# A change to a kernel

A Trainium2 kernel in Tile for eight cores. Each change is traced through the code before it is run; then its result is given, and at the end why.

## The inputs

From the reference program:

~~~python
kernel_name = 'mk_xattn_seq_d2_seqx_r2_f21963'
~~~

The reference program's inputs, by name, type and shape, before any split over the cores:

~~~text
x: bfloat16 [4, 1024, 512]
ctx_1024: bfloat16 [4, 1024, 512]
L0_xattn_Wq: bfloat16 [512, 512]
L0_xattn_bq: bfloat16 [512]
L0_xattn_Wk: bfloat16 [512, 512]
L0_xattn_bk: bfloat16 [512]
L0_xattn_Wv: bfloat16 [512, 512]
L0_xattn_bv: bfloat16 [512]
L0_xattn_Wo: bfloat16 [512, 512]
L0_xattn_bo: bfloat16 [512]
L0_xattn_gamma: bfloat16 [512]
L0_xattn_beta: bfloat16 [512]
L1_xattn_gamma: bfloat16 [512]
L1_xattn_beta: bfloat16 [512]
~~~

## The kernel

This version passes the check below.

~~~python
from concourse import bass, mybir
from concourse.masks import make_identity
from concourse.replica_groups import get_cc_xor_peer_info
BF = mybir.dt.bfloat16
FH = mybir.dt.float16
F32 = mybir.dt.float32
AF = mybir.ActivationFunctionType
ALU = mybir.AluOpType
ET = mybir.EngineType
SCALE = 1.0 / (32.0 ** 0.5)
def input_shard_spec():
    tok = (("core_a", "core_b"), "hbm", None)
    return {"x": tok, "ctx_1024": tok}
def kernel(tc, ins, outs):
    nc = tc.nc
    out = outs[0].rearrange("b s d -> (b s) d")
    out_r = out.rearrange("(r t p) d -> p r t d", r=8, p=128)
    x_in = ins["x"].rearrange("o (t p) d -> p (o t) d", p=128)
    c_in = ins["ctx_1024"].rearrange("o (t p) d -> p (o t) d", p=128)
    W = {k: ins["L0_xattn_W" + k].rearrange("(t p) d -> p t d", p=128) for k in "qkvo"}
    with (
        tc.sbuf_pool(name="cst", bufs=1) as cst,
        tc.sbuf_pool(name="pp", bufs=20) as pp,
        tc.sbuf_pool(name="wk", bufs=2) as wk,
        tc.psum_pool(name="ps_s", bufs=3) as ps_s,
        tc.psum_pool(name="ps_o", bufs=1) as ps_o,
        tc.psum_pool(name="ps_m", bufs=1) as ps_m,
    ):
        def c(shape, dt, name):
            return cst.tile(shape, dt, name=name)
        xn = c([128, 4, 512], BF, "xn")
        cn = c([128, 4, 512], BF, "cn")
        wn = {k: c([128, 4, 512], BF, "wn" + k) for k in "qkvo"}
        wT = {k: c([128, 4, 512], BF, "wT" + k) for k in "qkvo"}
        xT = c([128, 4, 512], BF, "xT")
        cT = c([128, 4, 512], BF, "cT")
        QT = [c([128, 512], FH, f"QT{i}") for i in range(4)]
        KA = [c([128, 512], FH, f"KA{i}") for i in range(4)]
        KB = [c([128, 512], FH, f"KB{i}") for i in range(4)]
        V0 = c([128, 4, 16, 33], BF, "V0")
        V1 = c([128, 4, 16, 33], BF, "V1")
        KV0 = c([128, 4, 512], BF, "KV0")
        KV1 = c([128, 4, 512], BF, "KV1")
        ks0 = c([128, 512], F32, "ks0")
        ks1 = c([128, 512], F32, "ks1")
        bqk = c([8, 128], BF, "bqk")
        bT = c([128, 8], F32, "bT")
        rows = {n: c([128, 512], BF, "r_" + n) for n in ("bv", "bo", "g0", "b0", "g1", "b1")}
        xb = c([128, 4, 512], F32, "xb")
        ident = c([128, 128], BF, "ident")
        idh = c([128, 128], FH, "idh")
        ones = c([128, 128], BF, "ones")
        ek = c([128, 4, 512], F32, "ek")
        khi = c([128, 4, 512], BF, "khi")
        klo = c([128, 4, 512], BF, "klo")
        fin = c([128, 4, 512], BF, "fin")
        gat = [c([128, 7, 512], BF, f"gat{i}") for i in range(4)]
        eps = c([128, 1], F32, "eps")
        mhalf = c([128, 1], F32, "mhalf")
        OT = c([128, 4, 4, 128], FH, "OT")
        coll = tc.collective(replica_groups=[list(range(8))],
                             shared_outs=[k[:] for k in KB] + [V1[:], KV1[:], ks1[:]] + [g[:] for g in gat],
                             sems=9)
        with coll as cc, tc.manual_schedule(engines={ET.Activation, ET.Pool, ET.SP}):
            s_k0, s_k, s_v, s_kv = cc.sems[0:4]
            s_out = cc.sems[4:8]
            sp, ac = nc.sync.dma_start, nc.scalar.dma_start
            sp(out=wn["k"][:, 0:1, :], in_=W["k"][:, 0:1, :])
            ac(out=cn[:, 0:2, :], in_=c_in[:, 0:2, :])
            sp(out=wn["q"][:, 0:1, :], in_=W["q"][:, 0:1, :])
            ac(out=bqk[0:4, :], in_=ins["L0_xattn_bq"].rearrange("(a p) -> a p", p=128))
            ac(out=bqk[4:8, :], in_=ins["L0_xattn_bk"].rearrange("(a p) -> a p", p=128))
            sp(out=xn[:, 0:2, :], in_=x_in[:, 0:2, :])
            sp(out=cn[:, 2:4, :], in_=c_in[:, 2:4, :])
            sp(out=wn["v"][:], in_=W["v"])
            sp(out=xn[:, 2:4, :], in_=x_in[:, 2:4, :])
            sp(out=rows["bv"][:], in_=ins["L0_xattn_bv"][:].partition_broadcast(128))
            sp(out=wn["k"][:, 1:4, :], in_=W["k"][:, 1:4, :])
            sp(out=wn["q"][:, 1:4, :], in_=W["q"][:, 1:4, :])
            sp(out=wn["o"][:], in_=W["o"])
            for n, k in (("bo", "L0_xattn_bo"), ("g0", "L0_xattn_gamma"), ("b0", "L0_xattn_beta"),
                         ("g1", "L1_xattn_gamma"), ("b1", "L1_xattn_beta")):
                sp(out=rows[n][:], in_=ins[k][:].partition_broadcast(128))
            make_identity(nc, ident[:])
            nc.gpsimd.tensor_scalar(out=idh[:], in0=ident[:], scalar1=1.0, scalar2=0.0, op0=ALU.mult, op1=ALU.add)
            nc.gpsimd.memset(ones[:], 1.0)
            nc.gpsimd.memset(V0[:, :, :, 32:33], 1.0)
            nc.gpsimd.memset(eps[:], 1e-5)
            nc.gpsimd.memset(mhalf[:], -0.5)
            pools = {"s": ps_s, "o": ps_o, "m": ps_m}
            def copy(e, o, i):
                (nc.vector.tensor_copy if e == "v" else nc.scalar.copy)(o, i)
            def trans(dst, src, t0, t1, e, pl="m"):
                n = (t1 - t0) * 128
                p = pools[pl].tile([128, 4, n], BF, name="tr", tag=pl)
                for t in range(t0, t1):
                    for dc in range(4):
                        nc.tensor.transpose(p[:, dc, (t - t0) * 128:(t - t0 + 1) * 128],
                                            src[:, t, dc * 128:(dc + 1) * 128], ident[:])
                copy(e, dst[:, :, t0 * 128:t1 * 128], p[:])
            def projT(dst, w, src, hg, c0, c1, e, pl="m"):
                bcol = hg + (4 if w == "k" else 0)
                p = pools[pl].tile([128, c1 - c0], F32, name="pj", tag=pl)
                for dc in range(4):
                    nc.tensor.matmul(p[:], lhsT=wT[w][:, dc, hg * 128:(hg + 1) * 128],
                                     rhs=src[:, dc, c0:c1], start=dc == 0, stop=dc == 3)
                if e == "v":
                    nc.vector.tensor_scalar(out=dst[hg][:, c0:c1], in0=p[:], scalar1=bT[:, bcol:bcol + 1],
                                            scalar2=None, op0=ALU.add)
                else:
                    nc.scalar.activation(out=dst[hg][:, c0:c1], in_=p[:], func=AF.Identity,
                                         bias=bT[:, bcol:bcol + 1], scale=1.0)
            def projV(kt, pl):
                p = pools[pl].tile([128, 512], F32, name="pv", tag=pl)
                for dc in range(4):
                    nc.tensor.matmul(p[:], lhsT=cT[:, dc, kt * 128:(kt + 1) * 128], rhs=wT["v"][:, dc, :],
                                     start=dc == 0, stop=dc == 3)
                nc.vector.tensor_tensor(out=V0[:, kt, :, 0:32], in0=p[:].rearrange("p (h d) -> p h d", d=32),
                                        in1=rows["bv"][:].rearrange("p (h d) -> p h d", d=32), op=ALU.add)
            def pair_send(sem, pairs):
                for arm in tc.SwitchCoreId([ET.Pool], n=256):
                    peer = get_cc_xor_peer_info(arm.logical, 1, node_id_4=arm.node_id_4)
                    for dst, src in pairs:
                        cc.remote_dma(dst, src, remote_sem=sem, pid=peer.peer_pid,
                                      routing_id=peer.peer_routing_id, dma_engine_mask=peer.peer_dma_mask)
                cc.wait_inc(sem, 16 * len(pairs), acquire=[d for d, _ in pairs])
            def kv(dc):
                p = ps_m.tile([128, 512], F32, name="pkv", tag="m")
                for kt in range(4):
                    nc.tensor.matmul(p[:], lhsT=khi[:, kt, dc * 128:(dc + 1) * 128], rhs=cn[:, kt, :],
                                     start=kt == 0, stop=kt == 3)
                nc.vector.tensor_copy(KV0[:, dc, :], p[:])
            def ksum():
                p = ps_m.tile([128, 512], F32, name="pks", tag="m")
                for i, kk in enumerate((khi, klo)):
                    for kt in range(4):
                        nc.tensor.matmul(p[:], lhsT=ones[:], rhs=kk[:, kt, :], start=i == 0 and kt == 0,
                                         stop=i == 1 and kt == 3)
                nc.vector.tensor_copy(ks0[:], p[:])
            def kvsend():
                pair_send(s_kv, [(KV1[:], KV0[:]), (ks1[:], ks0[:])])
                nc.gpsimd.tensor_tensor(out=ks0[:], in0=ks0[:], in1=ks1[:], op=ALU.add)
                nc.gpsimd.tensor_tensor(out=KV0[:], in0=KV0[:], in1=KV1[:], op=ALU.add)
            def kphi_a(t0, t1):
                nc.scalar.activation(out=ek[:, t0:t1], in_=cn[:, t0:t1], func=AF.Exp)
            def kphi_b(t):
                nc.vector.tensor_scalar(out=ek[:, t], in0=ek[:, t], scalar1=1.0, scalar2=1.0,
                                        op0=ALU.min, op1=ALU.subtract)
                nc.vector.tensor_tensor(out=ek[:, t], in0=ek[:, t], in1=cn[:, t], op=ALU.max)
                nc.vector.tensor_copy(khi[:, t], ek[:, t])
                nc.gpsimd.tensor_tensor(out=klo[:, t], in0=ek[:, t], in1=khi[:, t], op=ALU.subtract)
            def xbias():
                for t in range(4):
                    nc.gpsimd.tensor_tensor(out=xb[:, t], in0=xn[:, t], in1=rows["bo"][:], op=ALU.add)
            A, B = 0, 1
            steps = []
            def add(hg, q0, nq, side, kts):
                steps.append((hg, q0, nq, [(side, k) for k in kts]))
            for q0 in (0, 256):
                add(0, q0, 256, A, (0, 1)), add(0, q0, 256, A, (2, 3))
            for q0 in (0, 256):
                add(0, q0, 256, B, (0, 1)), add(0, q0, 256, B, (2, 3))
            for hg in (1, 2, 3):
                for s in (A, B):
                    add(hg, 0, 256, s, (0, 1)), add(hg, 0, 256, s, (2, 3))
            for q0 in (256, 384):
                for hg in (1, 2, 3):
                    add(hg, q0, 128, A, (0, 1, 2, 3)), add(hg, q0, 128, B, (0, 1, 2, 3))
            NS = len(steps)
            Stile, Ptile = {}, {}
            def emitS(n):
                hg, q0, nq, ks_ = steps[n]
                Stile[n] = [ps_s.tile([128, 2, len(ks_), nq], F32, name="S", tag="s") for _ in range(2)]
                for ki, (side, kt) in enumerate(ks_):
                    K = (KA, KB)[side][hg]
                    for h in range(4):
                        r = h * 32
                        nc.tensor.matmul(Stile[n][h // 2][:, h % 2, ki, :],
                                         lhsT=K[r:r + 32, kt * 128:(kt + 1) * 128],
                                         rhs=QT[hg][r:r + 32, q0:q0 + nq],
                                         start=True, stop=True, tile_position=(r, 0))
            def emitE(n):
                hg, q0, nq, ks_ = steps[n]
                Ptile[n] = []
                for i in range(2):
                    P = pp.tile([128, 2, len(ks_), nq], BF, name="P")
                    nc.scalar.activation(out=P[:], in_=Stile[n][i][:], func=AF.Exp, scale=SCALE)
                    Ptile[n].append(P)
            Ot = {}
            def emitAV(n, first, last):
                hg, q0, nq, ks_ = steps[n]
                nqt = nq // 128
                if first:
                    Ot[0] = ps_o.tile([128, nqt, 4, 33], F32, name="O", tag="o")
                O = Ot[0]
                st = first
                for h in range(4):
                    for ki, (side, kt) in enumerate(ks_):
                        for qt in range(nqt):
                            nc.tensor.matmul(O[:, qt, h, :],
                                             lhsT=Ptile[n][h // 2][:, h % 2, ki, qt * 128:(qt + 1) * 128],
                                             rhs=(V0, V1)[side][:, kt, hg * 4 + h, :], start=st,
                                             stop=last and ki == len(ks_) - 1, skip_group_check=True)
                            st = False
                if last:
                    rc = wk.tile([128, nqt, 4, 1], F32, name="rc", tag=f"rc{nqt}")
                    On = wk.tile([128, nqt, 4, 32], FH, name="On", tag=f"On{nqt}")
                    nc.vector.reciprocal(rc[:], O[:, :, :, 32:33])
                    nc.vector.tensor_tensor(out=On[:], in0=O[:, :, :, 0:32],
                                            in1=rc[:].broadcast_to([128, nqt, 4, 32]), op=ALU.mult)
                    return (hg, q0 // 128, nqt, On)
            def emitOT(a, pl="m"):
                hg, t0, nqt, On = a
                pt = pools[pl].tile([128, nqt, 128], FH, name="pt", tag=pl)
                for qt in range(nqt):
                    nc.tensor.transpose(pt[:, qt, :], On[:, qt].rearrange("p h d -> p (h d)"), idh[:])
                nc.vector.tensor_copy(OT[:, hg, t0:t0 + nqt], pt[:])
            def ln_tail(y, o, g, b):
                st = wk.tile([128, 6], F32, name="st")
                mv = wk.tile([128, 2], F32, name="mv")
                rs = wk.tile([128, 1], F32, name="rs")
                nc.vector.bn_stats(st[:], y)
                nc.vector.bn_aggr(mv[:], st[:])
                nc.gpsimd.tensor_tensor(out=rs[:], in0=mv[:, 1:2], in1=eps[:], op=ALU.add)
                nc.gpsimd.tensor_tensor(out=rs[:], in0=rs[:], in1=mhalf[:], op=ALU.pow)
                nc.vector.scalar_tensor_tensor(out=y, in0=y, scalar=mv[:, 0:1], in1=rows[g][:],
                                               op0=ALU.subtract, op1=ALU.mult)
                nc.vector.scalar_tensor_tensor(out=o, in0=y, scalar=rs[:], in1=rows[b][:],
                                               op0=ALU.mult, op1=ALU.add)
            T = {}
            def tail1(t, pl="m"):
                p = pools[pl].tile([128, 512], F32, name="po", tag=pl)
                for hg in range(4):
                    nc.tensor.matmul(p[:], lhsT=OT[:, hg, t], rhs=wT["o"][:, hg, :], start=hg == 0, stop=hg == 3)
                y = wk.tile([128, 512], F32, name="y")
                nc.vector.tensor_tensor(out=y[:], in0=p[:], in1=xb[:, t], op=ALU.add)
                x1 = wk.tile([128, 512], F32, name="x1")
                ln_tail(y[:], x1[:], "g0", "b0")
                T[t] = x1
            def tail2(t):
                x1 = T[t]
                eq = wk.tile([128, 512], F32, name="eq")
                nc.scalar.activation(out=eq[:], in_=x1[:], func=AF.Exp)
                nc.vector.tensor_scalar(out=eq[:], in0=eq[:], scalar1=1.0, scalar2=1.0,
                                        op0=ALU.min, op1=ALU.subtract)
                nc.vector.tensor_tensor(out=eq[:], in0=eq[:], in1=x1[:], op=ALU.max)
                qb = wk.tile([128, 512], BF, name="qb")
                nc.vector.tensor_copy(qb[:], eq[:])
                T[t, "e"] = eq
                T[t, "q"] = qb
            def tail3(t, pl="m", ol="m"):
                x1, eq, qb = T[t], T[t, "e"], T[t, "q"]
                px = pools[pl].tile([128, 4, 128], BF, name="px", tag=pl)
                for dc in range(4):
                    nc.tensor.transpose(px[:, dc], qb[:, dc * 128:(dc + 1) * 128], ident[:])
                x1T = wk.tile([128, 4, 128], BF, name="x1T")
                nc.vector.tensor_copy(x1T[:], px[:])
                pa = pools[ol].tile([128, 512], F32, name="pa", tag=ol)
                for dc in range(4):
                    nc.tensor.matmul(pa[:], lhsT=x1T[:, dc], rhs=KV0[:, dc, :], start=dc == 0, stop=dc == 3)
                z = wk.tile([128, 2], F32, name="z")
                nc.vector.scalar_tensor_tensor(out=eq[:], in0=eq[:], scalar=1.0, in1=ks0[:],
                                               op0=ALU.mult, op1=ALU.mult, accum_out=z[:, 0:1])
                nc.vector.tensor_scalar(out=z[:, 1:2], in0=z[:, 0:1], scalar1=1e-6, scalar2=None, op0=ALU.add)
                nc.vector.reciprocal(z[:, 0:1], z[:, 1:2])
                y2 = wk.tile([128, 512], F32, name="y2", tag="y")
                nc.vector.scalar_tensor_tensor(out=y2[:], in0=pa[:], scalar=z[:, 0:1], in1=x1[:],
                                               op0=ALU.mult, op1=ALU.add)
                ln_tail(y2[:], fin[:, t], "g1", "b1")
            def tail_send(t):
                for arm in tc.SwitchCoreId([ET.Pool, ET.SP], n=256):
                    r = arm.logical % 8
                    if r:
                        peer = get_cc_xor_peer_info(arm.logical, r, node_id_4=arm.node_id_4)
                        cc.remote_dma(gat[t][:, r - 1], fin[:, t], remote_sem=s_out[t], pid=peer.peer_pid,
                                      routing_id=peer.peer_routing_id, dma_engine_mask=peer.peer_dma_mask)
                    else:
                        inc = 0
                        for k in range(1, 8):
                            pr = get_cc_xor_peer_info(arm.logical + k, k, node_id_4=arm.node_id_4)
                            inc += bin(pr.peer_dma_mask).count("1")
                        cc.wait_inc(s_out[t], inc, acquire=[gat[t][:]])
                        nc.sync.dma_start(out=out[t * 128:(t + 1) * 128, :], in_=fin[:, t])
                        nc.sync.dma_start(out=out_r[:, 1:8, t, :], in_=gat[t][:])
            trans(wT["k"], wn["k"], 0, 1, "v", "m")
            trans(cT, cn, 0, 2, "v", "s")
            kphi_a(0, 2)
            trans(wT["q"], wn["q"], 0, 1, "a", "o")
            trans(xT, xn, 0, 2, "v", "s")
            pb = ps_m.tile([128, 8], BF, name="pb", tag="m")
            nc.tensor.transpose(pb[:], bqk[:], ident[0:8, 0:8])
            nc.vector.tensor_copy(bT[:], pb[:])
            projT(KA, "k", cT, 0, 0, 256, "v", "s")
            projT(QT, "q", xT, 0, 0, 256, "a", "o")
            trans(cT, cn, 2, 4, "v", "m")
            emitS(0)
            kphi_a(2, 4)
            fill = {n: [] for n in range(NS + 8)}
            pre = {n: [] for n in range(NS + 8)}
            avs = {n: [] for n in range(NS + 8)}
            F = lambda n, f, *a, **k: fill[n].append(lambda: f(*a, **k))
            PR = lambda n, f, *a, **k: pre[n].append(lambda: f(*a, **k))
            PR(0, projT, KA, "k", cT, 0, 256, 512, "v", "o")
            items = [
                (trans, xT, xn, 2, 4, "v"),
                (projT, QT, "q", xT, 0, 256, 512, "v"),
                (trans, wT["v"], wn["v"], 0, 2, "v"),
                (trans, wT["v"], wn["v"], 2, 4, "v"),
                (projV, 0), (projV, 1), (projV, 2), (projV, 3),
                (trans, wT["k"], wn["k"], 1, 2, "v"),
                (trans, wT["q"], wn["q"], 1, 2, "v"),
                (trans, wT["k"], wn["k"], 2, 4, "v"),
                (projT, KA, "k", cT, 1, 0, 512, "v"),
                (projT, QT, "q", xT, 1, 0, 512, "v"),
                (projT, KA, "k", cT, 2, 0, 512, "v"),
                (projT, KA, "k", cT, 3, 0, 512, "v"),
                (trans, wT["q"], wn["q"], 2, 4, "v"),
                (projT, QT, "q", xT, 2, 0, 512, "v"),
                (projT, QT, "q", xT, 3, 0, 512, "v"),
            ]
            at = [0, 0, 1, 1, 1, 2, 2, 3, 3, 4, 4, 4, 5, 5, 6, 6, 7, 7]
            for i, (it, n) in enumerate(zip(items, at)):
                F(n, *it, "mo"[i % 2])
            F(0, pair_send, s_k0, [(KB[0][:], KA[0][:])])
            F(4, pair_send, s_v, [(V1[:], V0[:])])
            F(7, pair_send, s_k, [(KB[i][:], KA[i][:]) for i in (1, 2, 3)])
            for t in range(4):
                F(9 + t, kphi_b, t)
            F(9, xbias)
            F(9, trans, wT["o"], wn["o"], 0, 2, "v")
            F(10, trans, wT["o"], wn["o"], 2, 4, "v")
            for dc in range(4):
                F(14 + dc, kv, dc)
            F(18, ksum)
            F(18, kvsend)
            order = [[0, 1, 4, 5], [2, 3, 6, 7]] + [list(range(8 + 4 * i, 12 + 4 * i)) for i in range(3)] + \
                    [[20 + 2 * i, 21 + 2 * i] for i in range(6)]
            seq = [(n, i == 0, i == len(g) - 1) for g in order for i, n in enumerate(g)]
            slot = 8
            for n, f_, l_ in seq:
                slot = max(slot, n + 1)
                while len(avs[slot]) >= 2:
                    slot += 1
                avs[slot].append((n, f_, l_))
            pend = []
            F(22, tail1, 0), F(23, tail1, 1)
            F(24, tail2, 0), F(25, tail2, 1)
            F(25, tail3, 0), F(26, tail3, 1)
            F(27, tail_send, 0), F(27, tail_send, 1)
            F(28, tail1, 2), F(29, tail2, 2), F(31, tail3, 2), F(32, tail_send, 2)
            for n in range(NS + 2):
                if n < NS:
                    emitE(n)
                for f_ in pre[n]:
                    f_()
                if n + 1 < NS:
                    emitS(n + 1)
                for a in pend:
                    emitOT(a)
                pend = []
                for a in avs[n]:
                    r = emitAV(*a)
                    if r:
                        pend.append(r)
                for f_ in fill[n]:
                    f_()
            for a in pend:
                emitOT(a)
            tail1(3), tail2(3), tail3(3), tail_send(3)
~~~

## The check

Each version is built for the chip and then run in the instruction-level simulator with its race detector on. The run must end, and the outputs must be finite and agree with the reference within bounds. A version can fail by a data race, a semaphore race, a deadlock, NaN or inf, wrong values, a read of memory that it has not written, or a refusal by the build. The simulator fills memory that was never written with NaN and refuses most reads of bytes that still belong to an earlier tile. Tile gives a tile its slot at its first write; tiles of one tag take their slots in the order in which the code first writes them, while other ready work may be reordered; a deadlock over slots is found when the kernel is built.

## Change 1, to the kernel above

~~~diff
--- before.py
+++ after.py
@@ -50,9 +50,10 @@
         ident = c([128, 128], BF, "ident")
         idh = c([128, 128], FH, "idh")
         ones = c([128, 128], BF, "ones")
+        avg = c([128, 128], BF, "avg")
         ek = c([128, 4, 512], F32, "ek")
         khi = c([128, 4, 512], BF, "khi")
-        klo = c([128, 4, 512], BF, "klo")
+        khl = c([128, 2, 512], BF, "khl")
         fin = c([128, 4, 512], BF, "fin")
         gat = [c([128, 7, 512], BF, f"gat{i}") for i in range(4)]
         eps = c([128, 1], F32, "eps")
@@ -60,10 +61,10 @@
         OT = c([128, 4, 4, 128], FH, "OT")
         coll = tc.collective(replica_groups=[list(range(8))],
                              shared_outs=[k[:] for k in KB] + [V1[:], KV1[:], ks1[:]] + [g[:] for g in gat],
-                             sems=9)
+                             sems=10)
         with coll as cc, tc.manual_schedule(engines={ET.Activation, ET.Pool, ET.SP}):
-            s_k0, s_k, s_v, s_kv = cc.sems[0:4]
-            s_out = cc.sems[4:8]
+            s_k0, s_k, s_v, s_kv, s_k2, s_k3 = cc.sems[0:6]
+            s_out = cc.sems[6:10]
             sp, ac = nc.sync.dma_start, nc.scalar.dma_start
             sp(out=wn["k"][:, 0:1, :], in_=W["k"][:, 0:1, :])
             ac(out=cn[:, 0:2, :], in_=c_in[:, 0:2, :])
@@ -84,6 +85,7 @@
             make_identity(nc, ident[:])
             nc.gpsimd.tensor_scalar(out=idh[:], in0=ident[:], scalar1=1.0, scalar2=0.0, op0=ALU.mult, op1=ALU.add)
             nc.gpsimd.memset(ones[:], 1.0)
+            nc.gpsimd.memset(avg[:], 1.0 / 128)
             nc.gpsimd.memset(V0[:, :, :, 32:33], 1.0)
             nc.gpsimd.memset(eps[:], 1e-5)
             nc.gpsimd.memset(mhalf[:], -0.5)
@@ -132,10 +134,8 @@
                 nc.vector.tensor_copy(KV0[:, dc, :], p[:])
             def ksum():
                 p = ps_m.tile([128, 512], F32, name="pks", tag="m")
-                for i, kk in enumerate((khi, klo)):
-                    for kt in range(4):
-                        nc.tensor.matmul(p[:], lhsT=ones[:], rhs=kk[:, kt, :], start=i == 0 and kt == 0,
-                                         stop=i == 1 and kt == 3)
+                for i in range(2):
+                    nc.tensor.matmul(p[:], lhsT=ones[:], rhs=khl[:, i, :], start=i == 0, stop=i == 1)
                 nc.vector.tensor_copy(ks0[:], p[:])
             def kvsend():
                 pair_send(s_kv, [(KV1[:], KV0[:]), (ks1[:], ks0[:])])
@@ -144,11 +144,17 @@
             def kphi_a(t0, t1):
                 nc.scalar.activation(out=ek[:, t0:t1], in_=cn[:, t0:t1], func=AF.Exp)
             def kphi_b(t):
-                nc.vector.tensor_scalar(out=ek[:, t], in0=ek[:, t], scalar1=1.0, scalar2=1.0,
-                                        op0=ALU.min, op1=ALU.subtract)
-                nc.vector.tensor_tensor(out=ek[:, t], in0=ek[:, t], in1=cn[:, t], op=ALU.max)
-                nc.vector.tensor_copy(khi[:, t], ek[:, t])
-                nc.gpsimd.tensor_tensor(out=klo[:, t], in0=ek[:, t], in1=khi[:, t], op=ALU.subtract)
+                g = nc.gpsimd
+                g.tensor_scalar(out=ek[:, t], in0=ek[:, t], scalar1=1.0, scalar2=-1.0, op0=ALU.mult, op1=ALU.add)
+                g.tensor_scalar(out=khi[:, t], in0=cn[:, t], scalar1=0.0, scalar2=3.0e38, op0=ALU.max, op1=ALU.min)
+                g.tensor_tensor(out=ek[:, t], in0=ek[:, t], in1=khi[:, t], op=ALU.min)
+                g.tensor_scalar(out=khi[:, t], in0=ek[:, t], scalar1=1.0, scalar2=0.0, op0=ALU.mult, op1=ALU.add)
+                if t:
+                    g.tensor_tensor(out=ek[:, 0], in0=ek[:, 0], in1=ek[:, t], op=ALU.add)
+            def kphi_c():
+                g = nc.gpsimd
+                g.tensor_scalar(out=khl[:, 0], in0=ek[:, 0], scalar1=1.0, scalar2=0.0, op0=ALU.mult, op1=ALU.add)
+                g.tensor_tensor(out=khl[:, 1], in0=ek[:, 0], in1=khl[:, 0], op=ALU.subtract)
             def xbias():
                 for t in range(4):
                     nc.gpsimd.tensor_tensor(out=xb[:, t], in0=xn[:, t], in1=rows["bo"][:], op=ALU.add)
@@ -215,7 +221,7 @@
                 for qt in range(nqt):
                     nc.tensor.transpose(pt[:, qt, :], On[:, qt].rearrange("p h d -> p (h d)"), idh[:])
                 nc.vector.tensor_copy(OT[:, hg, t0:t0 + nqt], pt[:])
-            def ln_tail(y, o, g, b):
+            def ln_tail(y, o, g, b, pool):
                 st = wk.tile([128, 6], F32, name="st")
                 mv = wk.tile([128, 2], F32, name="mv")
                 rs = wk.tile([128, 1], F32, name="rs")
@@ -223,32 +229,51 @@
                 nc.vector.bn_aggr(mv[:], st[:])
                 nc.gpsimd.tensor_tensor(out=rs[:], in0=mv[:, 1:2], in1=eps[:], op=ALU.add)
                 nc.gpsimd.tensor_tensor(out=rs[:], in0=rs[:], in1=mhalf[:], op=ALU.pow)
-                nc.vector.scalar_tensor_tensor(out=y, in0=y, scalar=mv[:, 0:1], in1=rows[g][:],
-                                               op0=ALU.subtract, op1=ALU.mult)
-                nc.vector.scalar_tensor_tensor(out=o, in0=y, scalar=rs[:], in1=rows[b][:],
-                                               op0=ALU.mult, op1=ALU.add)
+                if pool:
+                    nb = wk.tile([128, 1], F32, name="nb")
+                    nc.gpsimd.tensor_scalar(out=nb[:], in0=mv[:, 0:1], scalar1=rs[:], scalar2=-1.0,
+                                            op0=ALU.mult, op1=ALU.mult)
+                    nc.gpsimd.tensor_scalar(out=y, in0=y, scalar1=rs[:], scalar2=nb[:], op0=ALU.mult, op1=ALU.add)
+                    nc.gpsimd.tensor_tensor(out=y, in0=y, in1=rows[g][:], op=ALU.mult)
+                    nc.gpsimd.tensor_tensor(out=o, in0=y, in1=rows[b][:], op=ALU.add)
+                else:
+                    u = wk.tile([128, 512], F32, name="y", tag="y")
+                    nc.vector.scalar_tensor_tensor(out=u[:], in0=y, scalar=mv[:, 0:1], in1=rows[g][:],
+                                                   op0=ALU.subtract, op1=ALU.mult)
+                    nc.vector.scalar_tensor_tensor(out=o, in0=u[:], scalar=rs[:], in1=rows[b][:],
+                                                   op0=ALU.mult, op1=ALU.add)
             T = {}
+            def po_mm(p, t, hg, start):
+                nc.tensor.matmul(p[:], lhsT=OT[:, hg, t], rhs=wT["o"][:, hg, :], start=start, stop=hg == 3,
+                                 skip_group_check=True)
+            def po_res(p, t):
+                nc.tensor.matmul(p[:], lhsT=avg[:], rhs=rows["bo"][:], start=True, stop=False, skip_group_check=True)
+                for dc in range(4):
+                    nc.tensor.matmul(p[:, dc * 128:(dc + 1) * 128], lhsT=xT[:, dc, t * 128:(t + 1) * 128],
+                                     rhs=ident[:], start=False, stop=False, skip_group_check=True)
             def tail1(t, pl="m"):
                 p = pools[pl].tile([128, 512], F32, name="po", tag=pl)
                 for hg in range(4):
-                    nc.tensor.matmul(p[:], lhsT=OT[:, hg, t], rhs=wT["o"][:, hg, :], start=hg == 0, stop=hg == 3)
+                    po_mm(p, t, hg, hg == 0)
                 y = wk.tile([128, 512], F32, name="y")
                 nc.vector.tensor_tensor(out=y[:], in0=p[:], in1=xb[:, t], op=ALU.add)
-                x1 = wk.tile([128, 512], F32, name="x1")
-                ln_tail(y[:], x1[:], "g0", "b0")
-                T[t] = x1
-            def tail2(t):
+                T[t] = wk.tile([128, 512], F32, name="x1")
+                ln_tail(y[:], T[t][:], "g0", "b0", True)
+            def tail2(t, last=False):
                 x1 = T[t]
                 eq = wk.tile([128, 512], F32, name="eq")
+                rl = wk.tile([128, 512], F32, name="rl")
+                qb = wk.tile([128, 512], BF, name="qb")
                 nc.scalar.activation(out=eq[:], in_=x1[:], func=AF.Exp)
-                nc.vector.tensor_scalar(out=eq[:], in0=eq[:], scalar1=1.0, scalar2=1.0,
-                                        op0=ALU.min, op1=ALU.subtract)
-                nc.vector.tensor_tensor(out=eq[:], in0=eq[:], in1=x1[:], op=ALU.max)
-                qb = wk.tile([128, 512], BF, name="qb")
-                nc.vector.tensor_copy(qb[:], eq[:])
+                nc.vector.tensor_scalar(out=rl[:], in0=x1[:], scalar1=0.0, scalar2=None, op0=ALU.max)
+                if last:
+                    nc.vector.scalar_tensor_tensor(out=qb[:], in0=eq[:], scalar=-1.0, in1=rl[:], op0=ALU.add, op1=ALU.min)
+                nc.vector.scalar_tensor_tensor(out=eq[:], in0=eq[:], scalar=-1.0, in1=rl[:], op0=ALU.add, op1=ALU.min)
+                if not last:
+                    nc.gpsimd.tensor_scalar(out=qb[:], in0=eq[:], scalar1=1.0, scalar2=0.0, op0=ALU.mult, op1=ALU.add)
                 T[t, "e"] = eq
                 T[t, "q"] = qb
-            def tail3(t, pl="m", ol="m"):
+            def tail3(t, pl="m", ol="m", pool=True):
                 x1, eq, qb = T[t], T[t, "e"], T[t, "q"]
                 px = pools[pl].tile([128, 4, 128], BF, name="px", tag=pl)
                 for dc in range(4):
@@ -266,7 +291,7 @@
                 y2 = wk.tile([128, 512], F32, name="y2", tag="y")
                 nc.vector.scalar_tensor_tensor(out=y2[:], in0=pa[:], scalar=z[:, 0:1], in1=x1[:],
                                                op0=ALU.mult, op1=ALU.add)
-                ln_tail(y2[:], fin[:, t], "g1", "b1")
+                ln_tail(y2[:], fin[:, t], "g1", "b1", pool)
             def tail_send(t):
                 for arm in tc.SwitchCoreId([ET.Pool, ET.SP], n=256):
                     r = arm.logical % 8
@@ -302,37 +327,39 @@
             PR = lambda n, f, *a, **k: pre[n].append(lambda: f(*a, **k))
             PR(0, projT, KA, "k", cT, 0, 256, 512, "v", "o")
             items = [
-                (trans, xT, xn, 2, 4, "v"),
-                (projT, QT, "q", xT, 0, 256, 512, "v"),
-                (trans, wT["v"], wn["v"], 0, 2, "v"),
-                (trans, wT["v"], wn["v"], 2, 4, "v"),
-                (projV, 0), (projV, 1), (projV, 2), (projV, 3),
-                (trans, wT["k"], wn["k"], 1, 2, "v"),
-                (trans, wT["q"], wn["q"], 1, 2, "v"),
-                (trans, wT["k"], wn["k"], 2, 4, "v"),
-                (projT, KA, "k", cT, 1, 0, 512, "v"),
-                (projT, QT, "q", xT, 1, 0, 512, "v"),
-                (projT, KA, "k", cT, 2, 0, 512, "v"),
-                (projT, KA, "k", cT, 3, 0, 512, "v"),
-                (trans, wT["q"], wn["q"], 2, 4, "v"),
-                (projT, QT, "q", xT, 2, 0, 512, "v"),
-                (projT, QT, "q", xT, 3, 0, 512, "v"),
+                (0, trans, xT, xn, 2, 4, "v"),
+                (0, projT, QT, "q", xT, 0, 256, 512, "v"),
+                (1, trans, wT["v"], wn["v"], 0, 2, "v"),
+                (1, trans, wT["v"], wn["v"], 2, 4, "v"),
+                (2, projV, 0), (2, projV, 1), (3, projV, 2), (3, projV, 3),
+                (4, trans, wT["k"], wn["k"], 1, 2, "v"),
+                (4, trans, wT["q"], wn["q"], 1, 2, "v"),
+                (5, projT, KA, "k", cT, 1, 0, 512, "v"),
+                (5, projT, QT, "q", xT, 1, 0, 512, "v"),
+                (6, trans, wT["k"], wn["k"], 2, 4, "v"),
+                (6, trans, wT["q"], wn["q"], 2, 4, "v"),
+                (7, projT, KA, "k", cT, 2, 0, 512, "v"),
             ]
-            at = [0, 0, 1, 1, 1, 2, 2, 3, 3, 4, 4, 4, 5, 5, 6, 6, 7, 7]
-            for i, (it, n) in enumerate(zip(items, at)):
-                F(n, *it, "mo"[i % 2])
-            F(0, pair_send, s_k0, [(KB[0][:], KA[0][:])])
+            for i, it in enumerate(items):
+                F(it[0], *it[1:], "mo"[i % 2])
+            F(9, projT, QT, "q", xT, 2, 0, 512, "v")
+            F(11, projT, KA, "k", cT, 3, 0, 512, "v")
+            F(13, projT, QT, "q", xT, 3, 0, 512, "v")
+            F(0, kphi_b, 0), F(0, kphi_b, 1)
+            F(1, pair_send, s_k0, [(KB[0][:], KA[0][:])])
+            F(1, kphi_b, 2), F(1, kphi_b, 3)
             F(4, pair_send, s_v, [(V1[:], V0[:])])
-            F(7, pair_send, s_k, [(KB[i][:], KA[i][:]) for i in (1, 2, 3)])
-            for t in range(4):
-                F(9 + t, kphi_b, t)
+            F(5, kphi_c)
+            F(6, pair_send, s_k, [(KB[1][:], KA[1][:])])
+            F(9, pair_send, s_k2, [(KB[2][:], KA[2][:])])
             F(9, xbias)
-            F(9, trans, wT["o"], wn["o"], 0, 2, "v")
-            F(10, trans, wT["o"], wn["o"], 2, 4, "v")
+            F(12, pair_send, s_k3, [(KB[3][:], KA[3][:])])
+            F(15, trans, wT["o"], wn["o"], 0, 2, "v")
+            F(16, trans, wT["o"], wn["o"], 2, 4, "v")
             for dc in range(4):
-                F(14 + dc, kv, dc)
-            F(18, ksum)
-            F(18, kvsend)
+                F(17 + dc, kv, dc)
+            F(20, ksum)
+            F(20, kvsend)
             order = [[0, 1, 4, 5], [2, 3, 6, 7]] + [list(range(8 + 4 * i, 12 + 4 * i)) for i in range(3)] + \
                     [[20 + 2 * i, 21 + 2 * i] for i in range(6)]
             seq = [(n, i == 0, i == len(g) - 1) for g in order for i, n in enumerate(g)]
@@ -343,18 +370,27 @@
                     slot += 1
                 avs[slot].append((n, f_, l_))
             pend = []
-            F(22, tail1, 0), F(23, tail1, 1)
-            F(24, tail2, 0), F(25, tail2, 1)
-            F(25, tail3, 0), F(26, tail3, 1)
-            F(27, tail_send, 0), F(27, tail_send, 1)
-            F(28, tail1, 2), F(29, tail2, 2), F(31, tail3, 2), F(32, tail_send, 2)
+            F(21, tail1, 0), F(22, tail1, 1)
+            F(25, tail2, 0), F(26, tail2, 1)
+            F(26, tail3, 0), F(27, tail3, 1)
+            F(28, tail1, 2)
+            F(28, tail_send, 0), F(29, tail_send, 1)
+            F(31, tail2, 2)
+            P3 = {}
+            def last_po():
+                P3[0] = ps_s.tile([128, 512], F32, name="po3", tag="s")
+                po_res(P3[0], 3)
+                po_mm(P3[0], 3, 0, False)
+            F(30, last_po)
+            F(32, tail3, 2)
             for n in range(NS + 2):
                 if n < NS:
                     emitE(n)
                 for f_ in pre[n]:
                     f_()
                 if n + 1 < NS:
-                    emitS(n + 1)
+                    with tc.high_priority():
+                        emitS(n + 1)
                 for a in pend:
                     emitOT(a)
                 pend = []
@@ -365,5 +401,12 @@
                 for f_ in fill[n]:
                     f_()
             for a in pend:
-                emitOT(a)
-            tail1(3), tail2(3), tail3(3), tail_send(3)
+                emitOT(a, "s")
+            for hg in (1, 2, 3):
+                po_mm(P3[0], 3, hg, False)
+            T[3] = wk.tile([128, 512], F32, name="x1")
+            ln_tail(P3[0][:], T[3][:], "g0", "b0", False)
+            tail2(3, True)
+            tail_send(2)
+            tail3(3, "s", "s", False)
+            tail_send(3)
~~~

### Trace

1. Hunks in diff order.
- `avg` is added (256 B), `klo` (4096 B) becomes `khl` (2048 B).
- `sems` goes 9→10, with slices [0:6] and [6:10].
- `avg` is memset to 1/128.
- `ksum` uses 2 matmuls over `khl`.
- `kphi_b` moves wholly to Pool; `kphi_c` is new.
- `ln_tail` gets a `pool` switch, new tile `nb`, and `u` on tag "y".
- `po_mm` and `po_res` are new; `tail1` and `tail2` are rewritten (`rl`).
- Fills are rescheduled: K sends are split over `s_k`, `s_k2`, `s_k3`; tails move.
- `last_po` holds a tag "s" PSUM tile; `emitS` gets high priority; the epilogue is rewritten.

2. SBUF total.
- Old constants, with 32 B granules: xn/cn 8192, wn 16384, wT 16384, xT/cT 8192, QT/KA/KB 12288, V 8448, KV 8192, ks 4096, bqk+bT 288, rows 6144, xb 8192, three 128-wide squares 768, ek 8192, khi/klo 8192, fin 4096, gat 28672, eps/mhalf 64, OT 4096. The sum is 150880.
- `pp` is 20×2048 = 40960.
- `wk` per buffer: y, x1, eq 6144; qb, x1T 2048; On 768; six small tags 192. That is 9152, twice 18304. The old total is 210144.
- The change adds 256 − 2048 + 4096 (`rl`) + 64 (`nb`) = 2368, giving 212512.
- The Trainium skill's SBUF page puts the usable part at about 208 KiB. Against about 212,800 it fits by about 300 B. Any hidden constant tile would eat into that; none is printed.

3. Feature map values. Old: max(min(e^x,1)−1, x). New: `ek`=e^x−1, `khi`=clamp(x,0,3e38), then min. For x>0, e^x−1 ≥ x gives x, and an infinite exponential is cut by the min. For x<0 it gives e^x−1. The values agree. `khi[:, t]` is used as scratch and overwritten with the final value in the same call.

4. Does accumulation into `ek[:, 0]` spoil `khi[:, 0]`? `kphi_b(0)` writes `khi[:, 0]` before calls 1 to 3 add into `ek[:, 0]`, and Pool keeps code order. `kphi_c` at fill 5 follows fills 0 and 1. `khl[:,0]` is the bf16 part and `khl[:,1]` the remainder, so `ones` times both gives the same column sum within bf16 hi/lo precision. `kphi_a(2, 4)` precedes the loop. Every `khl` byte is written before `ksum` at fill 20.

5. Rescheduled projections. Steps: 0–3 hg0 A, 4–7 hg0 B, 8–11 hg1, 12–15 hg2, 16–19 hg3, then pairs from 20; NS=32. `emitS(n+1)` is traced before fill n.
- S(8) in trip 7 needs KA[1], QT[1]: fill 5, with `wT` block 1 from fill 4.
- S(12) in trip 11 needs KA[2] (fill 7) and QT[2] (fill 9), with `wT` blocks 2–3 from fill 6.
- S(16) in trip 15 needs KA[3] (11), QT[3] (13).
- KB reads: S(4) in trip 3 after fill 1; S(10) in trip 9 after fill 6; S(14) in trip 13 after fill 9; S(18) in trip 17 after fill 12.
All writers come first.

6. Semaphores. Each new send has its own semaphore and waits for 16×1; `s_kv` keeps 32. Indices 0–5 and 6–9 are disjoint. Both peers issue a send before waiting, in the same sequence, so the Pool queues cannot cross.

7. AV slots run: 0,1@8 … 12,13@14, 14@15, 15@16, 16@17, 19@20, 20@21, …, 31@32. The group 16–19 ends in slot 20, so its `emitOT` is in trip 21, ahead of fill 21's `tail1(0)`; `tail1(1)` follows in 22. The t=2 groups end in slots 22, 24, 26, with OT by trip 27, ahead of fill 28. For t=3, hg0 came from [2,3,6,7] (slot 11), so `last_po` at 30 has it. The others are transposed in trips 29, 31 and 33, before the epilogue's `po_mm`. The final `pend` list is empty.

8. Does `po3` collide with score tiles? One S tile is 2×2×256×4 = 4096 B, two banks; three slots plus "o" and "m" make 8 banks. All 64 S tiles are traced before fill 30, since `emitS(31)` is in trip 30. `po3` waits on S(30)'s second tile, which `emitE(30)` already reads. Afterwards two slots remain for `px` and `pa` of `tail3(3)`. High priority moves S earlier, but first writes within tag "s" keep code order.

9. Accumulation in `po3`. `avg` × `bo` with `start=True` covers all 512 columns: 128 × bo/128 = bo. The four `xT` slices with `ident` add x for tokens 384–511, and hg 0 to 3 add with `start=False`. The PSUM page says a matmul without the first flag adds where the bit is set, and the opening matmul set every column. Another group's first flag clears only its own bank × quadrants; `po3`'s bank stays its own until release. The residual is right.

10. Operand legality. `ln_tail(P3...)` takes the vector branch, so PSUM is read only by `bn_stats` and `scalar_tensor_tensor`, one PSUM tensor input each; Pool touches only `mv`, `rs`, `eps`, `mhalf`. The Pool branch receives SBUF `y` and `y2`. Algebra: y·rs − mean·rs, times g, plus b; the vector branch writes (y−mean)·g to `u`, then ·rs + b. Both agree with the old form.

11. `tail2`: min(e^x−1, max(x,0)) is the same function. With `last`, `qb` is written before `eq` is overwritten in place, so it reads the raw exponential.

12. `wk` slots, two per tag. First writes of "y": y0, y1, y2(0), y2(1), y(2), y2(2), u, y2(3), u. Is any predecessor held by a later instruction? The last `u` waits on the first `u`, consumed writing `T[3]`; y2(3) waits on y2(2), consumed in fill 32. x1 and eq of tiles 0 and 1 end in fills 26 and 27, before tiles 2 and 3. No cycle.

13. Sends. Core 0's Pool blocks in `tail_send(2)` until the other seven have sent; they do not wait for core 0 there, and `kvsend` is long past. `fin[:, 2]` comes from fill 32. No hang follows.

14. Weighing: values, order, slots and semaphores hold on the printed lines. The riskiest new access is the long-held `po3`, closed by `emitS(31)` preceding fill 30; the residual doubt is the SBUF margin of about 300 B. The forecast is a pass.

Verdict before the run: it passes the check (chance of passing: 82 in 100).

### Result

The version was refused by the build.

~~~text
AssertionError: tensor_tensor on nc.gpsimd: min with in0 dt.float32, in1 dt.bfloat16 and out dt.float32 has no Pool-engine datapath: with a floating-point out the Pool engine runs only pow, or add, subtract and mult on floating-point inputs (neuron-cc: NCC_IBIR766 "the Pool engine only supports pow/add/subtract/mult for float TensorTensor", or NCC_IXCG966 / NCC_IXCG083 when in0 is a 32- or 64-bit integer); use nc.vector.tensor_tensor
~~~

## Trying a fix

The message refuses a `tensor_tensor` on `nc.gpsimd` doing min with in0 float32, in1 bfloat16 and out float32. Only one printed line matches: in the new `kphi_b`, `g` is `nc.gpsimd`, and `g.tensor_tensor(out=ek[:, t], in0=ek[:, t], in1=khi[:, t], op=ALU.min)` takes `ek` as F32 and `khi` as BF. For floating-point tensors this Pool form has only pow, add, subtract and mult. The change brought the line in when it moved `kphi_b` to Pool; the old max ran on `nc.vector`. The repair can take the same min on an engine that has it, which the message names. The preceding `g.tensor_scalar` with max and min is another form, and tracing went past it. All other Pool `tensor_tensor` lines use add, subtract, mult or pow, so none repeats the slip.

~~~diff
--- before.py
+++ after.py
@@ -148,5 +148,5 @@
                 g.tensor_scalar(out=ek[:, t], in0=ek[:, t], scalar1=1.0, scalar2=-1.0, op0=ALU.mult, op1=ALU.add)
                 g.tensor_scalar(out=khi[:, t], in0=cn[:, t], scalar1=0.0, scalar2=3.0e38, op0=ALU.max, op1=ALU.min)
-                g.tensor_tensor(out=ek[:, t], in0=ek[:, t], in1=khi[:, t], op=ALU.min)
+                nc.vector.tensor_tensor(out=ek[:, t], in0=ek[:, t], in1=khi[:, t], op=ALU.min)
                 g.tensor_scalar(out=khi[:, t], in0=ek[:, t], scalar1=1.0, scalar2=0.0, op0=ALU.mult, op1=ALU.add)
                 if t:
~~~

The min keeps its operands and result, and Vector has that operation. Tile orders it after Pool's writes of `ek` and `khi` and before Pool's rewrite of `khi`; no tile or byte is added, and no circular wait arises. The refusal stopped tracing early, so later Pool `tensor_scalar` forms, ten semaphores, the held `po3` and the SBUF margin of about 300 B are untested. Those hidden risks outweigh that of the edit, but a pass is likelier. Chance of passing: 77 in 100.

The patched version passed the check.

The run confirms the cause: with the `min` on `nc.vector` the version builds and passes (the patched version was not run on a chip). The patch cures the fault for the check and leaves the function unchanged. It gives up a part of the change: `kphi_b` no longer runs wholly on Pool, and each of its four calls hands `ek[:, t]` to Vector and back. The later lines that the forecast called untested now build and pass together.

## Why change 1 failed

The deciding rule comes from the build's message: it goes by engine, instruction form and dtypes together, so an op that Pool accepts with scalars may be missing from its two-tensor form. Before the change these lines were protected because the feature map's two-tensor comparison, the `ALU.max` with `cn[:, t]`, ran on `nc.vector`, and Pool had only the subtraction for `klo`.

On a chip. The build refuses this version, so no program exists and nothing reaches a chip.

The trace in hindsight. Step 10 went wrong. Under "Operand legality" it covered only `ln_tail` and whether Pool touches PSUM; it never listed the op of each new `nc.gpsimd` instruction. Step 3 looked at the failing line but only for its values ("`khi`=clamp(x,0,3e38), then min"), and never asked whether the two-tensor form exists on Pool. Step 14's forecast of a pass fell with this gap.

The first kernel gave a hint, though no proof: its Pool `tensor_tensor` calls use only `ALU.add`, `ALU.subtract` and `ALU.pow`.

Step 2's byte sum recounts to 212512, which leaves about 300 B under about 212,800. Step 14 named that margin as the residual doubt, but the patched version keeps the same tiles and builds, so it was no fault.

Step 13 is wrong where it says that core 0's Pool blocks in `tail_send(2)`, and step 6 likewise treats `cc.wait_inc` as a wait on the Pool queue. By default `cc.wait_inc` only announces the count and holds no engine: core 0's later accesses to `gat[2]`, here the output DMA on `nc.sync` that reads it, wait for it. The conclusion that nothing hangs there is unaffected.

To carry over. When a change puts elementwise work on `nc.gpsimd`, check the op of every two-tensor instruction there: with a floating-point output Pool's `tensor_tensor` takes only pow, or add, subtract and mult on floating-point inputs, so `min` or `max` of two tensors is refused even where `tensor_scalar` with the same op builds.
